# A change to a kernel

A Trainium2 kernel in Tile. Each change is traced through the code before it is run; then its result is given, and at the end why.

## The inputs

From the reference program:

~~~python
kernel_name = 'mk_decoder_postln_d2_seqx_r8_577a51'
~~~

The reference program's inputs, by name, type and shape:

~~~text
x: float32 [8, 256, 128]
ctx_1024: float32 [8, 512, 128]
L0_attn_ln_att_g: float32 [128]
L0_attn_ln_att_b: float32 [128]
L0_attn_ln_ffn_g: float32 [128]
L0_attn_ln_ffn_b: float32 [128]
L0_attn_att_time_decay: float32 [128]
L0_attn_att_time_first: float32 [128]
L0_attn_att_mix_k: float32 [128]
L0_attn_att_mix_v: float32 [128]
L0_attn_att_mix_r: float32 [128]
L0_attn_att_wk: float32 [128, 128]
L0_attn_att_wv: float32 [128, 128]
L0_attn_att_wr: float32 [128, 128]
L0_attn_att_wo: float32 [128, 128]
L0_attn_ffn_mix_k: float32 [128]
L0_attn_ffn_mix_r: float32 [128]
L0_attn_ffn_wk: float32 [128, 512]
L0_attn_ffn_wv: float32 [512, 128]
L0_attn_ffn_wr: float32 [128, 128]
L0_xattn_q_w: float32 [128, 128]
L0_xattn_k_w: float32 [128, 128]
L0_xattn_norm_w: float32 [128]
L0_xattn_gate_w: float32 [128, 128]
L0_xattn_gate_b: float32 [128]
L0_ffn_Wr: float32 [8, 128]
L0_ffn_W1: float32 [8, 128, 512]
L0_ffn_b1: float32 [8, 512]
L0_ffn_Wo: float32 [512, 128]
L0_ffn_bo: float32 [128]
L0_ffn_gamma: float32 [128]
L0_ffn_beta: float32 [128]
L1_attn_W_attn: float32 [128, 384]
L1_attn_b_attn: float32 [384]
L1_attn_W_proj: float32 [128, 128]
L1_attn_b_proj: float32 [128]
L1_xattn_Wq: float32 [1024, 128]
L1_xattn_bq: float32 [1024]
L1_xattn_Wk: float32 [1024, 128]
L1_xattn_bk: float32 [1024]
L1_xattn_Wv: float32 [1024, 128]
L1_xattn_bv: float32 [1024]
L1_xattn_Wo: float32 [128, 1024]
L1_ffn_Wr: float32 [128, 8]
L1_ffn_br: float32 [8]
L1_ffn_W1: float32 [8, 128, 512]
L1_ffn_b1: float32 [8, 512]
L1_ffn_W2: float32 [8, 512, 128]
L1_ffn_b2: float32 [8, 128]
~~~

## The kernel

This version passes the check below.

~~~python
import math
from contextlib import ExitStack
import concourse.bass as bass
import concourse.tile as tile
from concourse import mybir
F32 = mybir.dt.float32
AF = mybir.ActivationFunctionType
ALU = mybir.AluOpType
AX = mybir.AxisListType
PSUM = bass.MemoryType.PSUM
P = 128
B, S, D = 8, 256, 128
SC = 512
NT = B * S // P
NC = SC // P
FF = 512
NF = FF // P
NE = 8
CAP = max(1, int(S / NE * 1.25))
HD1 = 8
NSTR = 8
HD2 = 64
NQ = 8
NEG = -1.0e30
UNDERFLOW = -87.3366
START = -1.0e38
COLS = "g_att b_att g_ffn b_ffn decay first mix_k mix_v mix_r fmix_k fmix_r s_bq s_bk".split()
BQ, BK, BV, B1 = len(COLS), len(COLS) + NQ, len(COLS) + 2 * NQ, len(COLS) + 3 * NQ
NCOL = B1 + NE * NF
ROWS = "norm_w gate_b bo gamma beta s_bv s_bproj br".split()
NROW = (len(ROWS) - 1) * D + NE
CONSTS = (
    ("ident", P), ("causal", P), ("upper", P), ("ones", P), ("strided", P), ("sub", 4), ("slot", CAP), ("ramp", NE),
)
NCONST = sum(n for _, n in CONSTS)
def spread(ap, axis, n):
    ap = ap.unsqueeze(axis)
    shape = list(ap.shape)
    shape[axis] = n
    return ap.to_broadcast(shape)
class Decoder:
    def __init__(self, ctx: ExitStack, tc: tile.TileContext, a: dict, out: bass.AP):
        self.tc, self.nc, self.a, self.out = tc, tc.nc, a, out
        nc = self.nc
        self.const = ctx.enter_context(tc.tile_pool(name="const", bufs=1))
        self.small = ctx.enter_context(tc.tile_pool(name="small", bufs=4))
        self.cst = self.load(self.const, a["consts"], [P, NCONST], "cst")
        at = 0
        for name, n in CONSTS:
            setattr(self, name, self.cst[:, at : at + n])
            at += n
        self.X = self.tile(self.const, [P, NT, D], "X")
        xr = a["x"].rearrange("b (j p) d -> p (b j) d", p=P)
        for g in range(4):
            nc.sync.dma_start(out=self.X[:, 4 * g : 4 * g + 4, :], in_=xr[:, 4 * g : 4 * g + 4, :])
        self.cols = self.load(self.const, a["cols"], [P, NCOL], "cols", nc.scalar)
        self.rows = self.load(self.const, a["rows"].partition_broadcast(P), [P, NROW], "rows", nc.scalar)
        self.mhalf = self.tile(self.const, [P, NT], "mhalf")
        nc.gpsimd.memset(self.mhalf, -0.5)
        self.negw = self.tile(self.const, [P, 1], "negw")
        nc.scalar.activation(self.negw, self.col("decay"), AF.Exp)
        nc.vector.tensor_scalar_mul(self.negw, self.negw, -1.0)
        self.scale1, self.scale2 = 1.0 / math.sqrt(HD1), 1.0 / math.sqrt(HD2)
        self.bq1 = self.tile(self.const, [P, 1], "bq1")
        nc.vector.tensor_scalar_mul(self.bq1, self.col("s_bq"), self.scale1)
        self.bq2 = self.tile(self.const, [P, NQ], "bq2")
        nc.vector.tensor_scalar_mul(self.bq2, self.cols[:, BQ : BQ + NQ], self.scale2)
    def load_first_layer(self, w):
        a, nc, load = self.a, self.nc, self.load
        self.wk, self.wv, self.wr, self.wo = (
            load(w, a[n], [D, D], n) for n in ("att_wk", "att_wv", "att_wr", "att_wo")
        )
        self.fwk = load(w, a["ffn_wk"], [D, FF], "ffn_wk")
        self.fwr = load(w, a["ffn_wr"], [D, D], "ffn_wr")
        self.fwv = load(w, a["ffn_wv"].rearrange("(c p) d -> p c d", p=P), [P, NF, D], "ffn_wv")
        self.q_w = load(w, a["q_w"], [D, D], "q_w")
        self.k_w = load(w, a["k_w"], [D, D], "k_w")
        self.gate_wT = load(w, a["gate_wT"], [D, D], "gate_wT")
        self.ctxN = self.tile(w, [P, B * NC, D], "ctxN")
        cr = a["ctx"].rearrange("b (j p) d -> p (b j) d", p=P)
        for g in range(4):
            at = slice(2 * SC * g, 2 * SC * (g + 1))
            nc.sync.dma_start(out=self.ctxT[:, at], in_=a["ctxT"][:, at])
            at = slice(2 * NC * g, 2 * NC * (g + 1))
            nc.sync.dma_start(out=self.ctxN[:, at, :], in_=cr[:, at, :])
        self.m_wrT = load(w, a["m_wrT"], [D, NE], "m_wrT")
        self.m_b1 = load(w, a["m_b1"], [NE, FF], "m_b1")
        self.m_w1 = load(w, a["m_w1"].rearrange("e h f -> h e f"), [D, NE, FF], "m_w1")
        self.m_wo = load(w, a["m_wo"].rearrange("(c p) d -> p c d", p=P), [P, NF, D], "m_wo")
    def load_second_layer(self, w):
        a, load, q = self.a, self.load, self.nc.gpsimd
        self.w_attn = load(w, a["w_attn"], [D, 3 * D], "w_attn", q)
        self.w_proj = load(w, a["w_proj"], [D, D], "w_proj", q)
        self.wqT = load(w, a["wqT"], [D, NQ * P], "wqT", q)
        self.wkT = load(w, a["wkT"], [D, NQ * P], "wkT", q)
        self.wvT = load(w, a["wvT"], [D, NQ * P], "wvT", q)
        self.xwoT = load(w, a["xwoT"].rearrange("(c p) d -> p c d", p=P), [P, NQ, D], "xwoT", q)
        self.f_wr = load(w, a["f_wr"], [D, NE], "f_wr", q)
        self.f_b2 = load(w, a["f_b2"], [NE, D], "f_b2", q)
    def load_last_experts(self, w):
        a, load, q = self.a, self.load, self.nc.gpsimd
        self.f_w1 = load(w, a["f_w1"].rearrange("e h f -> h e f"), [D, NE, FF], "f_w1", q)
        self.f_w2 = load(w, a["f_w2"].rearrange("e (c p) d -> p e c d", p=P), [P, NE, NF, D], "f_w2", q)
    def run(self):
        tc = self.tc
        with tc.tile_pool(name="w1", bufs=1) as w1:
            self.ctxT = self.tile(w1, [P, B * SC], "ctxT")
            with tc.tile_pool(name="w0", bufs=1) as w0:
                self.load_first_layer(w0)
                self.load_second_layer(w1)
                self.rwkv()
                self.gated_attention()
                self.top1_experts()
            with tc.tile_pool(name="w2", bufs=1) as w2:
                self.load_last_experts(w2)
                self.sparse_attention()
                self.cross_attention()
                self.top2_experts()
    def tile(self, pool, shape, name, bufs=None):
        return pool.tile(shape, F32, tag=name, name=name, bufs=bufs)
    def load(self, pool, src, shape, name, queue=None):
        t = self.tile(pool, shape, name)
        (queue or self.nc.sync).dma_start(out=t, in_=src)
        return t
    def col(self, name):
        at = COLS.index(name)
        return self.cols[:, at : at + 1]
    def row(self, name, n=D):
        at = ROWS.index(name) * D
        return self.rows[:, at : at + n]
    def mm(self, out, lhsT, rhs, start=True, stop=True):
        self.nc.tensor.matmul(out, lhsT=lhsT, rhs=rhs, start=start, stop=stop)
    def flip(self, out, in_):
        self.nc.tensor.transpose(out, in_, self.ident)
    def rsqrt(self, out, in_, n, mul, eps):
        t = self.tile(self.small, [P, NT], "rsq")
        self.nc.gpsimd.tensor_scalar(t[:, :n], in_, mul, eps, ALU.mult, ALU.add)
        self.nc.gpsimd.tensor_tensor(out, t[:, :n], self.mhalf[:, :n], ALU.pow)
    def normalize(self, out, in_, n, eps):
        nc = self.nc
        mv = self.tile(self.small, [P, NT, 2], "mv")
        for j in range(n):
            st = self.tile(self.small, [P, 6], "bnst")
            nc.vector.bn_stats(st, in_[:, j, :])
            nc.vector.bn_aggr(mv[:, j, :], st)
        rstd = self.tile(self.small, [P, NT], "rstd")
        self.rsqrt(rstd[:, :n], mv[:, :n, 1], n, 1.0, eps)
        for j in range(n):
            nc.vector.tensor_scalar(
                out[:, j, :], in_[:, j, :], mv[:, j, 0:1], rstd[:, j : j + 1], ALU.subtract, ALU.mult
            )
    def first_of(self, out, hit, n):
        nc = self.nc
        at = self.tile(self.small, [P, NT, NE], "first_at", 2)[:, :n, :]
        nc.vector.tensor_tensor(at, hit, spread(self.ramp, 1, n), ALU.mult)
        top = self.tile(self.small, [P, NT], "first_top", 2)[:, :n]
        nc.vector.tensor_reduce(top, at, AX.X, ALU.max)
        nc.vector.tensor_tensor(out, at, spread(top, 2, NE), ALU.is_equal)
    @staticmethod
    def overlapped(items, first, second, ahead=1):
        pending = []
        for item in items:
            pending.append((*item, first(*item)))
            if len(pending) > ahead:
                second(*pending.pop(0))
        for got in pending:
            second(*got)
    def shifted(self, pool, ps, src, gain, bias):
        nc = self.nc
        xh = self.tile(pool, [P, 4, D], "xh", 2)
        self.normalize(xh, src, 4, 1e-5)
        pt = self.tile(ps, [P, 4, P], "tr", 2)
        for j in range(4):
            self.flip(pt[:, j, :], xh[:, j, :])
        h = self.tile(pool, [P, 2, S + 1], "h", 2)
        nc.vector.memset(h[:, :, 0:1], 0.0)
        nc.scalar.activation(
            h[:, :, 1:], pt.rearrange("p (b j) t -> p b (j t)", b=2), AF.Identity, bias=self.col(bias), scale=self.col(gain)
        )
        d = self.tile(pool, [P, 2, S], "hd", 2)
        nc.vector.tensor_tensor(d, h[:, :, 1:], h[:, :, :S], ALU.subtract)
        return h[:, :, :S], d
    def mixed(self, pool, before, d, mix):
        m = self.tile(pool, [P, 2, S], mix, 2)
        self.nc.vector.scalar_tensor_tensor(m, d, self.col(mix), before, ALU.mult, ALU.add)
        return m.rearrange("p b t -> p (b t)")
    def rwkv(self):
        nc, tc, X = self.nc, self.tc, self.X
        N = 2 * S
        with tc.tile_pool(name="rw", bufs=1) as keep, tc.tile_pool(name="rp", bufs=2, space=PSUM) as ps:
            kT, vT, rT = (self.tile(keep, [P, B, S], n) for n in ("kT", "vT", "rT"))
            X1 = self.tile(keep, [P, NT, D], "X1")
            with tc.tile_pool(name="rt", bufs=2) as pool:
                for g in range(4):
                    at = slice(2 * g, 2 * g + 2)
                    before, d = self.shifted(pool, ps, X[:, 4 * g : 4 * g + 4, :], "g_att", "b_att")
                    for w, mix, dst in ((self.wk, "mix_k", kT), (self.wv, "mix_v", vT), (self.wr, "mix_r", rT)):
                        pm = self.tile(ps, [P, N], "pm")
                        self.mm(pm, w, self.mixed(pool, before, d, mix))
                        dst = dst[:, at, :].rearrange("p b t -> p (b t)")
                        if mix == "mix_r":
                            nc.scalar.activation(dst, pm, AF.Sigmoid)
                        else:
                            nc.scalar.copy(dst, pm)
                u = self.col("first")
                for g in range(4):
                    at = slice(2 * g, 2 * g + 2)
                    k, v = kT[:, at, :], vT[:, at, :]
                    o, p, q = (self.tile(pool, [P, 2, S + 1], n) for n in ("o", "p", "q"))
                    nc.gpsimd.memset(o[:, :, 0:1], START)
                    nc.gpsimd.memset(p[:, :, 0:1], 0.0)
                    nc.gpsimd.memset(q[:, :, 0:1], 0.0)
                    for b in range(2):
                        nc.vector.tensor_tensor_scan(
                            o[:, b, 1:], self.negw.to_broadcast([P, S]), k[:, b, :], START, ALU.add, ALU.max
                        )
                    was = o[:, :, :S]
                    e = self.tile(pool, [P, 4, 2, S], "e")
                    no = self.tile(pool, [P, 2, S], "no")
                    nc.vector.scalar_tensor_tensor(e[:, 0], was, self.negw, o[:, :, 1:], ALU.add, ALU.subtract)
                    nc.gpsimd.tensor_tensor(e[:, 1], k, o[:, :, 1:], ALU.subtract)
                    nc.vector.scalar_tensor_tensor(no, k, u, was, ALU.add, ALU.max)
                    nc.gpsimd.tensor_tensor(e[:, 2], was, no, ALU.subtract)
                    nc.vector.scalar_tensor_tensor(e[:, 3], k, u, no, ALU.add, ALU.subtract)
                    ef = e.rearrange("p f b t -> p (f b t)")
                    nc.scalar.activation(ef, ef, AF.Exp)
                    a2, b2, a1, b1 = (e[:, i] for i in range(4))
                    bv = self.tile(pool, [P, 2, S], "bv")
                    nc.gpsimd.tensor_tensor(bv, b2, v, ALU.mult)
                    for b in range(2):
                        nc.vector.tensor_tensor_scan(p[:, b, 1:], a2[:, b, :], bv[:, b, :], 0.0, ALU.mult, ALU.add)
                        nc.vector.tensor_tensor_scan(q[:, b, 1:], a2[:, b, :], b2[:, b, :], 0.0, ALU.mult, ALU.add)
                    num = self.tile(pool, [P, 2, S], "num")
                    den = self.tile(pool, [P, 2, S], "den")
                    nc.gpsimd.tensor_tensor(bv, b1, v, ALU.mult)
                    nc.vector.tensor_tensor(num, a1, p[:, :, :S], ALU.mult)
                    nc.vector.tensor_tensor(num, num, bv, ALU.add)
                    nc.gpsimd.tensor_tensor(den, a1, q[:, :, :S], ALU.mult)
                    nc.gpsimd.tensor_tensor(den, den, b1, ALU.add)
                    nc.vector.reciprocal(den, den)
                    nc.vector.tensor_tensor(num, num, den, ALU.mult)
                    nc.vector.tensor_tensor(num, num, rT[:, at, :], ALU.mult)
                    rw = num.rearrange("p b t -> p (b t)")
                    pa = self.tile(ps, [P, 4, D], "pt")
                    for j in range(4):
                        self.mm(pa[:, j, :], rw[:, P * j : P * (j + 1)], self.wo)
                    at = slice(4 * g, 4 * g + 4)
                    nc.vector.tensor_tensor(X1[:, at, :], X[:, at, :], pa, ALU.add)
            with tc.tile_pool(name="rf", bufs=2) as pool:
                for g in range(4):
                    at = slice(4 * g, 4 * g + 4)
                    before, d = self.shifted(pool, ps, X1[:, at, :], "g_ffn", "b_ffn")
                    mk = self.mixed(pool, before, d, "fmix_k")
                    mr = self.mixed(pool, before, d, "fmix_r")
                    kf = self.tile(pool, [P, NF, N], "kf")
                    for c in range(NF):
                        pm = self.tile(ps, [P, N], "pm")
                        self.mm(pm, self.fwk[:, P * c : P * (c + 1)], mk)
                        kr = self.tile(pool, [P, N], "kr")
                        nc.scalar.activation(kr, pm, AF.Relu)
                        nc.gpsimd.tensor_tensor(kf[:, c, :], kr, kr, ALU.mult)
                    pr = self.tile(ps, [P, 4, D], "pt")
                    for j in range(4):
                        self.mm(pr[:, j, :], mr[:, P * j : P * (j + 1)], self.fwr)
                    rf = self.tile(pool, [P, 4, D], "rf")
                    nc.scalar.activation(rf, pr, AF.Sigmoid)
                    pv = self.tile(ps, [P, 4, D], "pt")
                    for j in range(4):
                        for c in range(NF):
                            self.mm(pv[:, j, :], kf[:, c, P * j : P * (j + 1)], self.fwv[:, c, :], c == 0, c == NF - 1)
                    y = self.tile(pool, [P, 4, D], "y")
                    nc.gpsimd.tensor_tensor(y, X[:, at, :], X1[:, at, :], ALU.add)
                    nc.vector.tensor_tensor(rf, rf, pv, ALU.mult)
                    nc.vector.tensor_tensor(y, y, rf, ALU.add)
                    self.normalize(X[:, at, :], y, 4, 1e-5)
    def gated_attention(self):
        nc, tc, X = self.nc, self.tc, self.X
        scale = 1.0 / math.sqrt(D)
        with tc.tile_pool(name="ga", bufs=1) as keep, tc.tile_pool(name="gt", bufs=2) as pool:
            normed = self.tile(keep, [P, NT, D], "normed")
            alpha = self.tile(keep, [P, NT, D], "alpha")
            nT = self.tile(keep, [P, B * S], "nT")
            qT = self.tile(keep, [P, B * S], "qT")
            with tc.tile_pool(name="gp", bufs=2, space=PSUM) as ps:
                pq = self.tile(ps, [P, S], "pq")
                self.mm(pq[:, :D], self.q_w, self.k_w)
                qk = self.tile(keep, [D, D], "qk")
                nc.vector.tensor_copy(qk, pq[:, :D])
                for b in range(B):
                    at, cols = slice(2 * b, 2 * b + 2), slice(S * b, S * (b + 1))
                    ss = self.tile(self.small, [P, 2], "ss")
                    for j in range(2):
                        sq = self.tile(pool, [P, D], "sq")
                        nc.scalar.activation(sq, X[:, 2 * b + j, :], AF.Square, accum_out=ss[:, j : j + 1])
                    rs = self.tile(self.small, [P, 2], "rs")
                    self.rsqrt(rs, ss, 2, 1.0 / D, 1e-6)
                    pt = self.tile(ps, [P, 4, P], "tr")
                    for j in range(2):
                        i = 2 * b + j
                        nc.vector.scalar_tensor_tensor(
                            normed[:, i, :], X[:, i, :], rs[:, j : j + 1], self.row("norm_w"), ALU.mult, ALU.mult
                        )
                        self.flip(pt[:, j, :], X[:, i, :])
                    for j in range(2):
                        self.flip(pt[:, 2 + j, :], normed[:, 2 * b + j, :])
                    xT = self.tile(pool, [P, 2, P], "xT")
                    nc.scalar.copy(xT, pt[:, 0:2, :])
                    nc.vector.tensor_copy(nT[:, cols], pt[:, 2:4, :].rearrange("p j t -> p (j t)"))
                    pg = self.tile(ps, [P, 2, D], "pg")
                    for j in range(2):
                        self.mm(pg[:, j, :], xT[:, j, :], self.gate_wT)
                    nc.vector.tensor_tensor(alpha[:, at, :], pg, spread(self.row("gate_b"), 1, 2), ALU.add)
                    nc.scalar.activation(alpha[:, at, :], alpha[:, at, :], AF.Sigmoid)
                    pq = self.tile(ps, [P, S], "pq")
                    self.mm(pq, qk, nT[:, cols])
                    nc.scalar.mul(qT[:, cols], pq, scale)
            with tc.tile_pool(name="gs", bufs=2, space=PSUM) as ps:
                y = {}
                def weigh(b, j):
                    own = P * (j + 1)
                    W, query = SC + own, qT[:, S * b + P * j : S * b + own]
                    sc = self.tile(ps, [P, 2 * SC], "sc")
                    self.mm(sc[:, :SC], query, self.ctxT[:, SC * b : SC * (b + 1)])
                    self.mm(sc[:, SC:W], query, nT[:, S * b : S * b + own])
                    nc.vector.tensor_tensor(sc[:, W - P : W], sc[:, W - P : W], self.causal, ALU.add)
                    nm = self.tile(self.small, [P, 1], "g_nm")
                    nc.vector.tensor_reduce(nm, sc[:, :W], AX.X, ALU.max, negate=True)
                    pr = self.tile(pool, [P, SC + S], "pr")
                    sm = self.tile(self.small, [P, 1], "g_sm")
                    nc.scalar.activation(pr[:, :W], sc[:, :W], AF.Exp, bias=nm, accum_out=sm)
                    rd = self.tile(self.small, [P, 1], "g_rd")
                    nc.vector.reciprocal(rd, sm)
                    return pr, rd
                def gather(b, j, got):
                    pr, rd = got
                    i, last = 2 * b + j, NC + j
                    prT = self.tile(pool, [P, NC + 2, P], "prT")
                    t1 = self.tile(ps, [P, 4, P], "t1")
                    for c in range(NC):
                        self.flip(t1[:, c, :], pr[:, P * c : P * (c + 1)])
                    nc.scalar.copy(prT[:, :NC, :], t1)
                    t2 = self.tile(ps, [P, 2, P], "t2", 1)
                    for c in range(j + 1):
                        self.flip(t2[:, c, :], pr[:, SC + P * c : SC + P * (c + 1)])
                    nc.vector.tensor_copy(prT[:, NC : last + 1, :], t2[:, : j + 1, :])
                    ph = self.tile(ps, [P, D], "ph", 1)
                    for c in range(last + 1):
                        value = self.ctxN[:, NC * b + c, :] if c < NC else normed[:, 2 * b + c - NC, :]
                        self.mm(ph, prT[:, c, :], value, c == 0, c == last)
                    if j == 0:
                        y[b] = self.tile(pool, [P, 2, D], "y")
                    d = self.tile(pool, [P, D], "d")
                    nc.vector.scalar_tensor_tensor(d, ph, rd, X[:, i, :], ALU.mult, ALU.subtract)
                    nc.gpsimd.tensor_tensor(d, d, alpha[:, i, :], ALU.mult)
                    nc.vector.scalar_tensor_tensor(y[b][:, j, :], X[:, i, :], 2.0, d, ALU.mult, ALU.add)
                    if j:
                        self.normalize(X[:, 2 * b : 2 * b + 2, :], y[b], 2, 1e-5)
                self.overlapped([(b, j) for b in range(B) for j in range(2)], weigh, gather)
    def top1_experts(self):
        nc, tc, X = self.nc, self.tc, self.X
        N = 4 * P
        with tc.tile_pool(name="mt", bufs=2) as pool, tc.tile_pool(name="mp", bufs=2, space=PSUM) as ps:
            def route(g):
                pt = self.tile(ps, [P, 4, P], "tr")
                for j in range(4):
                    self.flip(pt[:, j, :], X[:, 4 * g + j, :])
                xT = self.tile(pool, [P, 4, P], "xT")
                nc.scalar.copy(xT, pt)
                pl = self.tile(ps, [P, 4, NE], "misc")
                for j in range(4):
                    self.mm(pl[:, j, :], xT[:, j, :], self.m_wrT)
                top = self.tile(self.small, [P, 4], "m_top")
                nc.vector.tensor_reduce(top, pl, AX.X, ALU.max)
                hit = self.tile(self.small, [P, 4, NE], "m_hit")
                nc.vector.tensor_tensor(hit, pl, spread(top, 2, NE), ALU.is_equal)
                mask = self.tile(self.small, [P, 4, NE], "m_mask")
                self.first_of(mask, hit, 4)
                pmk = self.tile(ps, [NE, 4, P], "misc")
                for j in range(4):
                    self.flip(pmk[:, j, :], mask[:, j, :])
                maskT = self.tile(pool, [NE, 4, P], "maskT")
                nc.vector.tensor_copy(maskT, pmk)
                xeT = self.tile(pool, [P, NE, 4, P], "xeT")
                for j in range(4):
                    xe = self.tile(pool, [P, NE, D], "xe")
                    nc.vector.tensor_tensor(
                        xe, spread(X[:, 4 * g + j, :], 1, NE), spread(mask[:, j, :], 2, D), ALU.mult
                    )
                    for h in range(2):
                        pt = self.tile(ps, [P, 4, P], "tr")
                        for e in range(4):
                            self.flip(pt[:, e, :], xe[:, 4 * h + e, :])
                        put = nc.scalar.copy if h else nc.vector.tensor_copy
                        put(xeT[:, 4 * h : 4 * h + 4, j, :], pt)
                return maskT, xeT
            def work(g, got):
                maskT, xeT = got
                at = slice(4 * g, 4 * g + 4)
                inter = self.tile(pool, [P, NF, N], "inter")
                for c in range(NF):
                    cut = slice(P * c, P * (c + 1))
                    ph = self.tile(ps, [P, N], "ph")
                    self.mm(ph, self.m_b1[:, cut], maskT.rearrange("p j t -> p (j t)"), True, False)
                    for e in range(NE):
                        self.mm(ph, self.m_w1[:, e, cut], xeT[:, e].rearrange("p j t -> p (j t)"), False, e == NE - 1)
                    nc.scalar.activation(inter[:, c, :], ph, AF.Gelu)
                po = self.tile(ps, [P, 4, D], "po")
                for j in range(4):
                    for c in range(NF):
                        self.mm(po[:, j, :], inter[:, c, P * j : P * (j + 1)], self.m_wo[:, c, :], c == 0, c == NF - 1)
                y = self.tile(pool, [P, 4, D], "y")
                nc.gpsimd.tensor_tensor(y, X[:, at, :], spread(self.row("bo"), 1, 4), ALU.add)
                nc.vector.tensor_tensor(y, y, po, ALU.add)
                z = self.tile(pool, [P, 4, D], "z")
                self.normalize(z, y, 4, 1e-12)
                nc.gpsimd.tensor_tensor(z, z, spread(self.row("gamma"), 1, 4), ALU.mult)
                nc.gpsimd.tensor_tensor(y, X[:, at, :], spread(self.row("beta"), 1, 4), ALU.add)
                nc.vector.tensor_tensor(y, y, z, ALU.add)
                self.normalize(X[:, at, :], y, 4, 1e-5)
            self.overlapped([(g,) for g in range(4)], route, work)
    def sparse_attention(self):
        nc, tc, X = self.nc, self.tc, self.X
        first = P - NSTR
        with tc.tile_pool(name="st", bufs=2) as pool, tc.tile_pool(name="sp", bufs=1, space=PSUM) as ps:
            made = {}
            def project(b):
                pt = self.tile(ps, [P, 4, P], "tr", 2)
                for j in range(2):
                    self.flip(pt[:, j, :], X[:, 2 * b + j, :])
                xT = self.tile(pool, [P, S], "xT")
                nc.scalar.copy(xT, pt[:, 0:2, :].rearrange("p j t -> p (j t)"))
                pq = self.tile(ps, [P, 2, S], "tr", 2)
                for n in range(2):
                    self.mm(pq[:, n, :], self.w_attn[:, D * n : D * (n + 1)], xT)
                qT = self.tile(pool, [P, S], "qT")
                nc.scalar.activation(qT, pq[:, 0, :], AF.Identity, bias=self.bq1, scale=self.scale1)
                kT = self.tile(pool, [P, 4, S], "kT")
                for v in range(4):
                    nc.vector.tensor_scalar(
                        kT[:, v, :], pq[:, 1, :], self.col("s_bk"), self.sub[:, v : v + 1], ALU.add, ALU.mult
                    )
                wv = self.w_attn[:, 2 * D : 3 * D]
                pv = self.tile(ps, [P, 3, D], "misc")
                for j in range(2):
                    self.mm(pv[:, j, :], xT[:, P * j : P * (j + 1)], wv)
                xs = self.tile(pool, [P, 4, NSTR], "xs")
                nc.gpsimd.tensor_copy(xs, spread(xT[:, first:P], 1, 4))
                self.mm(pv[:32, 2, :], xs.rearrange("p v k -> p (v k)"), wv)
                val = self.tile(pool, [P, 2, D], "val")
                nc.vector.tensor_tensor(val, pv[:, 0:2, :], spread(self.row("s_bv"), 1, 2), ALU.add)
                vals = self.tile(pool, [32, D], "vals")
                nc.vector.tensor_tensor(vals, pv[:32, 2, :], self.row("s_bv")[:32], ALU.add)
                nc.vector.tensor_tensor(vals, vals, self.strided[:32], ALU.mult)
                made[b] = qT, kT, val, vals, self.tile(pool, [P, 2, D], "o")
            def weigh(b, j, i):
                if (j, i) == (0, 0):
                    project(b)
                qT, kT = made[b][:2]
                if i == 0:
                    made[b, j] = self.tile(self.small, [P, 16], "s_sm")
                sm = made[b, j]
                own, ch = slice(P * j, P * (j + 1)), slice(32 * i, 32 * (i + 1))
                W = P + NSTR * j
                s = self.tile(pool, [P, 4, P + NSTR], "s", 4)
                p0 = self.tile(ps, [P, 4, P], "p0", 2)
                self.mm(p0, qT[ch, own], kT[ch, :, own])
                nc.vector.tensor_tensor(s[:, :, :P], p0, spread(self.causal, 1, 4), ALU.add)
                if j:
                    p1 = self.tile(ps, [P, 4, NSTR], "p1")
                    self.mm(p1, qT[ch, own], kT[ch, :, first:P])
                    nc.vector.tensor_copy(s[:, :, P:], p1)
                nm = self.tile(self.small, [P, 4], "s_nm")
                nc.vector.tensor_reduce(nm, s[:, :, :W], AX.X, ALU.max, negate=True)
                for v in range(4):
                    nc.scalar.activation(
                        s[:, v, :W], s[:, v, :W], AF.Exp, bias=nm[:, v : v + 1],
                        accum_out=sm[:, 4 * i + v : 4 * i + v + 1],
                    )
                return s
            def gather(b, j, i, s):
                _, _, val, vals, o = made[b]
                ch = slice(32 * i, 32 * (i + 1))
                if i == 0:
                    made["po"] = self.tile(ps, [P, D], "po")
                po = made["po"]
                if j:
                    p1 = self.tile(ps, [32, P], "p1")
                    ss = self.tile(pool, [P, 4, NSTR], "ss")
                    nc.vector.tensor_copy(ss, s[:, :, P:])
                    self.flip(p1, ss.rearrange("p v k -> p (v k)"))
                    ssT = self.tile(pool, [32, P], "ssT")
                    nc.vector.tensor_copy(ssT, p1)
                pt = self.tile(ps, [P, 4, P], "tr", 2)
                for v in range(4):
                    self.flip(pt[:, v, :], s[:, v, :P])
                sT = self.tile(pool, [P, 4, P], "sT")
                nc.vector.tensor_copy(sT, pt)
                if j:
                    self.mm(po[:, ch], ssT, vals[:, ch], True, False)
                for v in range(4):
                    h = slice(32 * i + HD1 * v, 32 * i + HD1 * (v + 1))
                    self.mm(po[:, h], sT[:, v, :], val[:, j, h], not j, not j or v == 3)
                if i < 3:
                    return
                rd = self.tile(self.small, [P, 16], "s_rd")
                nc.vector.reciprocal(rd, made.pop((b, j)))
                nc.vector.tensor_tensor(
                    o[:, j, :].rearrange("p (h d) -> p h d", d=HD1),
                    po.rearrange("p (h d) -> p h d", d=HD1),
                    spread(rd, 2, HD1),
                    ALU.mult,
                )
                if j:
                    finish(b, o)
            def finish(b, o):
                pt = self.tile(ps, [P, 4, P], "tr", 2)
                for j in range(2):
                    self.flip(pt[:, j, :], o[:, j, :])
                oT = self.tile(pool, [P, 2, P], "oT")
                nc.scalar.copy(oT, pt[:, 0:2, :])
                pj = self.tile(ps, [P, 2, D], "misc")
                for j in range(2):
                    self.mm(pj[:, j, :], oT[:, j, :], self.w_proj)
                at = slice(2 * b, 2 * b + 2)
                y = self.tile(pool, [P, 2, D], "y")
                nc.gpsimd.tensor_tensor(y, X[:, at, :], spread(self.row("s_bproj"), 1, 2), ALU.add)
                nc.vector.tensor_tensor(y, y, pj, ALU.add)
                self.normalize(X[:, at, :], y, 2, 1e-5)
            self.overlapped([(b, j, i) for b in range(B) for j in range(2) for i in range(4)], weigh, gather, 2)
    def cross_attention(self):
        nc, tc, X = self.nc, self.tc, self.X
        with tc.tile_pool(name="cb", bufs=2) as big, tc.tile_pool(name="ct", bufs=2) as pool, tc.tile_pool(
            name="cp", bufs=2, space=PSUM
        ) as ps:
            made = {}
            def queries(b):
                pt = self.tile(ps, [P, 4, P], "tr")
                for j in range(2):
                    self.flip(pt[:, j, :], X[:, 2 * b + j, :])
                xT = self.tile(pool, [P, S], "xT")
                nc.scalar.copy(xT, pt[:, 0:2, :].rearrange("p j t -> p (j t)"))
                kT = self.tile(big, [P, NQ, SC], "kT")
                val = self.tile(big, [P, NC, NQ * P], "val")
                qT = self.tile(big, [P, NQ, S], "qT")
                made[b] = xT, qT, kT, val
            def project(b, c):
                xT, qT, kT, val = made[b]
                memory = self.ctxT[:, SC * b : SC * (b + 1)]
                pk = self.tile(ps, [P, SC], "pj", 1)
                self.mm(pk, self.wkT[:, P * c : P * (c + 1)], memory)
                nc.vector.tensor_scalar_add(kT[:, c, :], pk, self.cols[:, BK + c : BK + c + 1])
                n, half = c // 2, slice(SC * (c % 2), SC * (c % 2 + 1))
                pv = self.tile(ps, [P, SC], "pj", 1)
                self.mm(pv, memory[:, P * n : P * (n + 1)], self.wvT[:, half])
                nc.scalar.copy(val[:, n, half], pv)
                pq = self.tile(ps, [P, S], "pj", 1)
                self.mm(pq, self.wqT[:, P * c : P * (c + 1)], xT)
                nc.scalar.activation(qT[:, c, :], pq, AF.Identity, bias=self.bq2[:, c : c + 1], scale=self.scale2)
            def weigh(b, c):
                _, qT, kT, _ = made[b]
                got = []
                for j in range(2):
                    sc = self.tile(ps, [P, 2, SC], "sc")
                    for h in range(2):
                        ch = slice(HD2 * h, HD2 * (h + 1))
                        self.mm(sc[:, h, :], qT[ch, c, P * j : P * (j + 1)], kT[ch, c, :])
                    nm = self.tile(self.small, [P, 2], "c_nm")
                    nc.vector.tensor_reduce(nm, sc, AX.X, ALU.max, negate=True)
                    pr = self.tile(pool, [P, 2, SC], "pr", 4)
                    sm = self.tile(self.small, [P, 2], "c_sm")
                    rd = self.tile(self.small, [P, 2], "c_rd")
                    for h in range(2):
                        nc.scalar.activation(
                            pr[:, h, :], sc[:, h, :], AF.Exp, bias=nm[:, h : h + 1], accum_out=sm[:, h : h + 1]
                        )
                    nc.vector.reciprocal(rd, sm)
                    for h in range(2):
                        nc.gpsimd.tensor_scalar_mul(pr[:, h, :], pr[:, h, :], rd[:, h : h + 1])
                    got.append(pr)
                if c == 0 and b + 1 < B:
                    queries(b + 1)
                if b + 1 < B:
                    project(b + 1, c)
                return got
            def gather(b, c, got):
                if c == 0:
                    made["cT"] = self.tile(big, [P, NQ, S], "cT", 1)
                cT, val = made["cT"], made[b][3]
                prT = [self.tile(pool, [P, NC, S], "prT", 3) for _ in range(2)]
                for j in range(2):
                    for h in range(2):
                        pt = self.tile(ps, [P, 4, P], "tr")
                        for n in range(NC):
                            self.flip(pt[:, n, :], got[j][:, h, P * n : P * (n + 1)])
                        put = nc.scalar.copy if h else nc.vector.tensor_copy
                        put(prT[h][:, :, P * j : P * (j + 1)], pt)
                pc = self.tile(ps, [P, 2, S], "pc", 1)
                for n in range(NC):
                    for h in range(2):
                        at = P * c + HD2 * h
                        self.mm(
                            pc[HD2 * h : HD2 * (h + 1), 0, :], val[:, n, at : at + HD2], prT[h][:, n, :],
                            n == 0, n == NC - 1,
                        )
                nc.scalar.activation(cT[:, c, :], pc[:, 0, :], AF.Identity, bias=self.cols[:, BV + c : BV + c + 1])
                if c == NQ - 1:
                    finish(b, cT)
            def finish(b, cT):
                po = self.tile(ps, [P, 2, S], "pc", 1)
                po = po.rearrange("p a (j d) -> p (a j) d", d=D)[:, 0:2, :]
                for j in range(2):
                    for c in range(NQ):
                        self.mm(po[:, j, :], cT[:, c, P * j : P * (j + 1)], self.xwoT[:, c, :], c == 0, c == NQ - 1)
                at = slice(2 * b, 2 * b + 2)
                y = self.tile(pool, [P, 2, D], "y")
                nc.vector.tensor_tensor(y, X[:, at, :], po, ALU.add)
                self.normalize(X[:, at, :], y, 2, 1e-5)
            queries(0)
            for c in range(NQ):
                project(0, c)
            self.overlapped([(b, c) for b in range(B) for c in range(NQ)], weigh, gather)
    def top2_experts(self):
        nc, tc, X = self.nc, self.tc, self.X
        NS = NE * CAP
        M = B * CAP
        cuts = [(n, min(3 * CAP, NS - n)) for n in range(0, NS, 3 * CAP)]
        with tc.tile_pool(name="tk", bufs=1) as keep, tc.tile_pool(name="tt", bufs=2) as pool:
            big = [P, NT, NE]
            gateT = self.tile(keep, [NE, NT, P], "gateT")
            bufT = self.tile(keep, [P, NE, B, CAP], "bufT")
            yT = self.tile(keep, [P, B, NE, CAP], "yT")
            backT = self.tile(keep, [3 * CAP, NT, 3, P], "backT")
            with tc.tile_pool(name="tp", bufs=2, space=PSUM) as ps:
                pl = self.tile(ps, big, "pl", 1)
                for g in range(4):
                    pt = self.tile(ps, [P, 4, P], "tr")
                    for j in range(4):
                        self.flip(pt[:, j, :], X[:, 4 * g + j, :])
                    xT = self.tile(pool, [P, 4, P], "xT")
                    nc.scalar.copy(xT, pt)
                    for j in range(4):
                        self.mm(pl[:, 4 * g + j, :], xT[:, j, :], self.f_wr)
                z, prob, hit, one, sel, pos, keeps, gate = (
                    self.tile(keep, big, n) for n in ("z", "prob", "hit", "one", "sel", "pos", "keeps", "gate")
                )
                top = self.tile(keep, [P, NT], "t_top")
                nc.vector.tensor_tensor(z, pl, spread(self.row("br", NE), 1, NT), ALU.add)
                nc.vector.tensor_reduce(top, z, AX.X, ALU.max)
                nc.vector.tensor_tensor(z, z, spread(top, 2, NE), ALU.subtract)
                nc.scalar.activation(prob, z, AF.Exp)
                sm = self.tile(keep, [P, NT], "t_sm")
                nc.vector.tensor_reduce(sm, prob, AX.X, ALU.add)
                nc.vector.reciprocal(sm, sm)
                nc.vector.tensor_tensor(prob, prob, spread(sm, 2, NE), ALU.mult)
                nc.vector.tensor_scalar_max(z, z, UNDERFLOW)
                nc.vector.tensor_scalar(hit, z, 0.0, None, ALU.is_equal)
                self.first_of(one, hit, NT)
                nc.vector.scalar_tensor_tensor(z, one, NEG, z, ALU.mult, ALU.add)
                nc.vector.tensor_reduce(top, z, AX.X, ALU.max)
                nc.vector.tensor_tensor(hit, z, spread(top, 2, NE), ALU.is_equal)
                self.first_of(sel, hit, NT)
                nc.vector.tensor_tensor(sel, sel, one, ALU.add)
                pp = self.tile(ps, [P, 2, B, NE], "pp", 1)
                halves = sel.rearrange("p (b j) e -> p j b e", j=2)
                self.mm(pp[:, 0], self.upper, halves[:, 0])
                self.mm(pp[:, 1], self.upper, halves[:, 1], True, False)
                self.mm(pp[:, 1], self.ones, halves[:, 0], False, True)
                nc.vector.tensor_copy(pos, pp.rearrange("p j b e -> p b j e"))
                nc.vector.tensor_scalar(keeps, pos, float(CAP), None, ALU.is_lt)
                nc.vector.tensor_tensor(keeps, keeps, sel, ALU.mult)
                nc.vector.tensor_tensor(gate, prob, keeps, ALU.mult)
                nc.vector.scalar_tensor_tensor(pos, pos, 1.0, keeps, ALU.add, ALU.mult)
                nc.vector.tensor_scalar_add(pos, pos, -1.0)
                for b in range(B):
                    pb = self.tile(ps, [P, NE, CAP], "pb")
                    pg = self.tile(ps, [NE, 2, P], "tr")
                    for j in range(2):
                        i = 2 * b + j
                        put = self.tile(pool, [P, NE, CAP], "put")
                        nc.vector.tensor_tensor(
                            put, spread(self.slot, 1, NE), spread(pos[:, i, :], 2, CAP), ALU.is_equal
                        )
                        self.mm(pb, X[:, i, :], put, j == 0, j == 1)
                        back = self.tile(pool, [P, NE, CAP], "back")
                        nc.gpsimd.tensor_tensor(back, put, spread(gate[:, i, :], 2, CAP), ALU.mult)
                        back = back.rearrange("p e s -> p (e s)")
                        pt = self.tile(ps, [P, 4, P], "tr")
                        for n, (lo, w) in enumerate(cuts):
                            self.flip(pt[:w, n, :], back[:, lo : lo + w])
                        nc.scalar.copy(backT[:, i, 0:2, :], pt[: 3 * CAP, 0:2, :])
                        w = cuts[2][1]
                        nc.vector.tensor_copy(backT[:w, i, 2, :], pt[:w, 2, :])
                        self.flip(pg[:, j, :], gate[:, i, :])
                    nc.vector.tensor_copy(gateT[:, 2 * b : 2 * b + 2, :], pg)
                    nc.scalar.copy(bufT[:, :, b, :], pb)
            with tc.tile_pool(name="te", bufs=2, space=PSUM) as ps:
                for e in range(NE):
                    h = self.tile(pool, [P, NF, M], "h")
                    for c in range(NF):
                        ph = self.tile(ps, [P, M], "ph")
                        self.mm(ph, self.f_w1[:, e, P * c : P * (c + 1)], bufT[:, e].rearrange("p b s -> p (b s)"))
                        at = B1 + NF * e + c
                        nc.scalar.activation(h[:, c, :], ph, AF.Relu, bias=self.cols[:, at : at + 1])
                    py = self.tile(ps, [P, B, CAP], "py")
                    for c in range(NF):
                        self.mm(py, self.f_w2[:, e, c, :], h[:, c, :], c == 0, c == NF - 1)
                    nc.vector.tensor_copy(yT[:, :, e, :], py)
                for b in range(B):
                    slots = yT[:, b].rearrange("p e s -> p (e s)")
                    pt = self.tile(ps, [P, 3, D], "tr")
                    for n, (lo, w) in enumerate(cuts):
                        self.flip(pt[:w, n, :], slots[:, lo : lo + w])
                    ys = self.tile(pool, [3 * CAP, 3, D], "ys")
                    nc.scalar.copy(ys[:, 0:2, :], pt[: 3 * CAP, 0:2, :])
                    w = cuts[2][1]
                    nc.vector.tensor_copy(ys[:w, 2, :], pt[:w, 2, :])
                    po = self.tile(ps, [P, 2, D], "po")
                    for j in range(2):
                        i = 2 * b + j
                        self.mm(po[:, j, :], gateT[:, i, :], self.f_b2, True, False)
                        for n, (_, w) in enumerate(cuts):
                            self.mm(po[:, j, :], backT[:w, i, n, :], ys[:w, n, :], False, n == 2)
                    y = self.tile(pool, [P, 2, D], "y")
                    nc.vector.tensor_tensor(y, X[:, 2 * b : 2 * b + 2, :], po, ALU.add)
                    last = self.tile(pool, [P, 2, D], "last")
                    self.normalize(last, y, 2, 1e-5)
                    nc.sync.dma_start(out=self.out[b].rearrange("(j p) d -> p j d", p=P), in_=last)
def constants():
    import numpy as np
    p = np.arange(P)[:, None]
    f = np.arange(P)[None, :]
    parts = {
        "ident": p == f,
        "causal": np.where(f <= p, 0.0, NEG),
        "upper": p < f,
        "ones": np.ones((P, P)),
        "strided": (p // NSTR) % 4 == (f // HD1) % 4,
        "sub": (p // HD1) % 4 == np.arange(4)[None, :],
        "slot": np.broadcast_to(np.arange(CAP), (P, CAP)),
        "ramp": np.broadcast_to(np.arange(NE, 0, -1), (P, NE)),
    }
    return np.concatenate([parts[name].astype(np.float32) for name, _ in CONSTS], axis=1)
def laid_out(i):
    import numpy as np
    a0, x0, m0, a1, x1, m1 = (
        lambda name, at=at: np.asarray(i[at + name])
        for at in ("L0_attn_", "L0_xattn_", "L0_ffn_", "L1_attn_", "L1_xattn_", "L1_ffn_")
    )
    mix = [a0(n) for n in "att_mix_k att_mix_v att_mix_r ffn_mix_k ffn_mix_r".split()]
    norms = [a0(n) for n in "ln_att_g ln_att_b ln_ffn_g ln_ffn_b att_time_decay att_time_first".split()]
    b_attn = a1("b_attn").reshape(3, D)
    cols = [*norms, *mix, b_attn[0], b_attn[1]]
    cols = [v[None] for v in cols] + [x1(n).reshape(NQ, P) for n in ("bq", "bk", "bv")] + [m1("b1").reshape(NE * NF, P)]
    rows = [x0("norm_w"), x0("gate_b"), m0("bo"), m0("gamma"), m0("beta"), b_attn[2], a1("b_proj"), m1("br")]
    ctx = np.asarray(i["ctx_1024"])
    got = {
        "x": np.asarray(i["x"]),
        "ctx": ctx,
        "ctxT": ctx.reshape(B * SC, D).T,
        "consts": constants(),
        "cols": np.concatenate(cols, axis=0).T,
        "rows": np.concatenate(rows),
        "q_w": x0("q_w"),
        "k_w": x0("k_w"),
        "gate_wT": x0("gate_w").T,
        "m_wrT": m0("Wr").T,
        "m_b1": m0("b1"),
        "m_w1": m0("W1"),
        "m_wo": m0("Wo"),
        "w_attn": a1("W_attn"),
        "w_proj": a1("W_proj"),
        "wqT": x1("Wq").T,
        "wkT": x1("Wk").T,
        "wvT": x1("Wv").T,
        "xwoT": x1("Wo").T,
        "f_wr": m1("Wr"),
        "f_b2": m1("b2"),
        "f_w1": m1("W1"),
        "f_w2": m1("W2"),
    }
    got |= {n: a0(n) for n in "att_wk att_wv att_wr att_wo ffn_wk ffn_wv ffn_wr".split()}
    return {n: np.ascontiguousarray(v) for n, v in got.items()}
def kernel(**inputs):
    import concourse.bacc as bacc
    from concourse.bass_utils import run_bass_kernel_spmd
    nc = bacc.Bacc("TRN2", target_bir_lowering=False, num_devices=1)
    arrays, aps = {}, {}
    for name, v in laid_out(inputs).items():
        arrays[f"in_{name}_dram"] = v
        aps[name] = nc.dram_tensor(f"in_{name}_dram", v.shape, mybir.dt.from_np(v.dtype), kind="ExternalInput").ap()
    out = nc.dram_tensor("out_dram", (B, S, D), F32, kind="ExternalOutput").ap()
    with tile.TileContext(nc) as tc, ExitStack() as ctx:
        Decoder(ctx, tc, aps, out).run()
    r = run_bass_kernel_spmd(nc, [arrays], core_ids=[0])
    return r.results[0]["out_dram"]
~~~

## The check

Each version is built for the chip and then run in the instruction-level simulator with its race detector on. The run must end, and the outputs must be finite and agree with the reference within bounds. A version can fail by a data race, a semaphore race, a deadlock, NaN or inf, wrong values, a read of memory that it has not written, or a refusal by the build. The simulator fills memory that was never written with NaN and refuses most reads of bytes that still belong to an earlier tile. Tile gives a tile its slot at its first write; tiles of one tag take their slots in the order in which the code first writes them, while other ready work may be reordered; a deadlock over slots is found when the kernel is built.

## Change 1, to the kernel above

~~~diff
--- before.py
+++ after.py
@@ -533,7 +533,7 @@
             name="cp", bufs=2, space=PSUM
         ) as ps:
             made = {}
-            def queries(b):
+            def begin(b):
                 pt = self.tile(ps, [P, 4, P], "tr")
                 for j in range(2):
                     self.flip(pt[:, j, :], X[:, 2 * b + j, :])
@@ -543,19 +543,24 @@
                 val = self.tile(big, [P, NC, NQ * P], "val")
                 qT = self.tile(big, [P, NQ, S], "qT")
                 made[b] = xT, qT, kT, val
-            def project(b, c):
+            def project(b, c, what):
+                if b == B:
+                    return
                 xT, qT, kT, val = made[b]
                 memory = self.ctxT[:, SC * b : SC * (b + 1)]
-                pk = self.tile(ps, [P, SC], "pj", 1)
-                self.mm(pk, self.wkT[:, P * c : P * (c + 1)], memory)
-                nc.vector.tensor_scalar_add(kT[:, c, :], pk, self.cols[:, BK + c : BK + c + 1])
-                n, half = c // 2, slice(SC * (c % 2), SC * (c % 2 + 1))
-                pv = self.tile(ps, [P, SC], "pj", 1)
-                self.mm(pv, memory[:, P * n : P * (n + 1)], self.wvT[:, half])
-                nc.scalar.copy(val[:, n, half], pv)
-                pq = self.tile(ps, [P, S], "pj", 1)
-                self.mm(pq, self.wqT[:, P * c : P * (c + 1)], xT)
-                nc.scalar.activation(qT[:, c, :], pq, AF.Identity, bias=self.bq2[:, c : c + 1], scale=self.scale2)
+                ps1 = self.tile(ps, [P, SC], "pj", 1)
+                if what == "k":
+                    self.mm(ps1, self.wkT[:, P * c : P * (c + 1)], memory)
+                    nc.vector.tensor_scalar_add(kT[:, c, :], ps1, self.cols[:, BK + c : BK + c + 1])
+                elif what == "v":
+                    n, half = c // 2, slice(SC * (c % 2), SC * (c % 2 + 1))
+                    self.mm(ps1, memory[:, P * n : P * (n + 1)], self.wvT[:, half])
+                    nc.scalar.copy(val[:, n, half], ps1)
+                else:
+                    self.mm(ps1[:, :S], self.wqT[:, P * c : P * (c + 1)], xT)
+                    nc.scalar.activation(
+                        qT[:, c, :], ps1[:, :S], AF.Identity, bias=self.bq2[:, c : c + 1], scale=self.scale2
+                    )
             def weigh(b, c):
                 _, qT, kT, _ = made[b]
                 got = []
@@ -577,12 +582,11 @@
                     for h in range(2):
                         nc.gpsimd.tensor_scalar_mul(pr[:, h, :], pr[:, h, :], rd[:, h : h + 1])
                     got.append(pr)
-                if c == 0 and b + 1 < B:
-                    queries(b + 1)
-                if b + 1 < B:
-                    project(b + 1, c)
                 return got
             def gather(b, c, got):
+                if c == 0 and b + 1 < B:
+                    begin(b + 1)
+                project(b + 1, c, "v")
                 if c == 0:
                     made["cT"] = self.tile(big, [P, NQ, S], "cT", 1)
                 cT, val = made["cT"], made[b][3]
@@ -594,20 +598,20 @@
                             self.flip(pt[:, n, :], got[j][:, h, P * n : P * (n + 1)])
                         put = nc.scalar.copy if h else nc.vector.tensor_copy
                         put(prT[h][:, :, P * j : P * (j + 1)], pt)
-                pc = self.tile(ps, [P, 2, S], "pc", 1)
+                    project(b + 1, c, "k" if j else "q")
+                pc = self.tile(ps, [P, S], "pc", 1)
                 for n in range(NC):
                     for h in range(2):
                         at = P * c + HD2 * h
                         self.mm(
-                            pc[HD2 * h : HD2 * (h + 1), 0, :], val[:, n, at : at + HD2], prT[h][:, n, :],
+                            pc[HD2 * h : HD2 * (h + 1), :], val[:, n, at : at + HD2], prT[h][:, n, :],
                             n == 0, n == NC - 1,
                         )
-                nc.scalar.activation(cT[:, c, :], pc[:, 0, :], AF.Identity, bias=self.cols[:, BV + c : BV + c + 1])
+                nc.scalar.activation(cT[:, c, :], pc, AF.Identity, bias=self.cols[:, BV + c : BV + c + 1])
                 if c == NQ - 1:
                     finish(b, cT)
             def finish(b, cT):
-                po = self.tile(ps, [P, 2, S], "pc", 1)
-                po = po.rearrange("p a (j d) -> p (a j) d", d=D)[:, 0:2, :]
+                po = self.tile(ps, [P, 2, D], "pc", 1)
                 for j in range(2):
                     for c in range(NQ):
                         self.mm(po[:, j, :], cT[:, c, P * j : P * (j + 1)], self.xwoT[:, c, :], c == 0, c == NQ - 1)
@@ -615,10 +619,12 @@
                 y = self.tile(pool, [P, 2, D], "y")
                 nc.vector.tensor_tensor(y, X[:, at, :], po, ALU.add)
                 self.normalize(X[:, at, :], y, 2, 1e-5)
-            queries(0)
-            for c in range(NQ):
-                project(0, c)
-            self.overlapped([(b, c) for b in range(B) for c in range(NQ)], weigh, gather)
+            with tc.manual_schedule(engines={mybir.EngineType.PE}):
+                begin(0)
+                for c in range(NQ):
+                    for what in "kvq":
+                        project(0, c, what)
+                self.overlapped([(b, c) for b in range(B) for c in range(NQ)], weigh, gather)
     def top2_experts(self):
         nc, tc, X = self.nc, self.tc, self.X
         NS = NE * CAP
~~~

### Trace

**Step 1. The diff, hunk by hunk.**
- `queries(b)` becomes `begin(b)` with the same body: PSUM tag "tr", SBUF tags "xT", "kT", "val" and "qT".
- `project(b, c)` becomes `project(b, c, what)`: one "pj" tile `ps1` of [P, SC] per call, with branches "k", "v" and query, and an early return at `b == B`.
- `weigh` loses its `queries(b + 1)` and `project(b + 1, c)` calls.
- `gather` now calls `begin(b + 1)` at c == 0 and `project(b + 1, c, "v")` at its top. A further `project` call follows each j of the transpose loop.
- The "pc" tile becomes [P, S], and its matmul output and the ScalarE read lose one index.
- `finish` takes "pc" as [P, 2, D] with no rearrange.
- The driver now sits inside `tc.manual_schedule(engines={mybir.EngineType.PE})`.

**Step 2. Names and membership.** Is any call left under an old name? `queries` was called in `weigh` and in the driver. The first call is removed and the second is `begin(0)`. `weigh` unpacks `_, qT, kT, _ = made[b]`, which still matches the four-tuple `xT, qT, kT, val`. `gather` reads `made[b][3]`, which is val. Nothing is left over.

**Step 3. Order of calls.** `overlapped` with ahead=1 gives weigh(0,0), weigh(0,1), gather(0,0), weigh(0,2), gather(0,1), and so on. At the batch edge it gives weigh(0,7), gather(0,6), weigh(1,0), gather(0,7), weigh(1,1), gather(1,0).

Is `made[1]` present when weigh(1,0) runs? It is set in gather(0,0), seven gathers earlier. Does weigh(1,0) read written bytes? It reads `qT[ch, 0, ...]` and `kT[ch, 0, :]`, both projected in gather(0,0). In general weigh(b+1,c) comes after gather(b,c). The tightest case is c=7: gather(0,7) is followed by weigh(1,1), and weigh(1,7) comes far later. Every operand has a writer.

**Step 4. Coverage of the projections.** The new line `project(b + 1, c, "k" if j else "q")` sits at the depth of `for h`, inside `for j`. It therefore runs once with "q" (j=0) and once with "k" (j=1). The "v" call precedes the loop.

For c=0 the value piece is n=0, half 0:512. For c=3 it is n=1, half 512:1024. For c=7 it is n=3, half 512:1024. All eight pieces of [4, 1024] are filled by the end of gather(b,7). The first reader of val[b+1] is gather(b+1,0), which comes later. For batch 0, the prologue loops "kvq" over all c. For b=7, `project(8, ...)` returns before `made[8]` is looked up, and `begin` is guarded by `b + 1 < B`. Coverage is complete.

**Step 5. Slots of the "big" pool, two each for kT, val and qT.** Could batch 2 overwrite batch 0 too early? `begin(2)` and the first writes of batch 2 are in gather(1,0).
- kT[0] and qT[0] were last read by weigh(0,7).
- val[0] was last read by the pc matmuls of gather(0,7), which precede gather(1,0).

The new tiles wait on matmuls that stand earlier in the PE order, so the fixed order cannot place a waiter before its releaser. "xT" has two slots. xT[0] was last read by the prologue query projection at c=7, before xT[2]. "cT" has one slot, and its batch 1 write in gather(1,0) follows the reads of finish(0), also earlier on PE.

**Step 6. Deadlock under a pinned PE order.** The question is whether the head of the PE queue can wait for something behind it.
- "pj", one bank: each `ps1` is freed by one VectorE or ScalarE read, directly after its matmul. Those reads write kT, val or qT, whose slots are covered in step 5.
- "tr", two banks: in gather the order is four flips, copy, four flips, copy, query projection, then the same with the key projection. Each copy writes prT. "prT" has three slots and two are taken per gather. Gather g+1 needs a slot freed by gather g's pc matmuls, which are earlier on PE.
- "sc", two slots of two banks: the matmuls of weigh(g+1) need the Exp of weigh(g). That Exp writes "pr", which has four slots, two per weigh. Its slots come from weigh(g-2), read by the flips of gather(g-2). In code order gather(g-2) precedes weigh(g), so those flips are already ahead.
- "pc", one bank: gather(b+1,0) needs the `po` of finish(b) read by the VectorE add into "y". "y" is freed by `normalize`, which has no PE work.

The first writes of "tr", "pj", "sc" and "pc" are all on PE, so pinned order and slot order coincide. The small tags c_nm, c_sm and c_rd have four slots and are released by ScalarE, VectorE or GpSimd work on the same weigh. No cycle appears.

**Step 7. PSUM space and groups.** Banks: "tr" 2, "pj" 1, "sc" 2 × 2 = 4, "pc" 1, total 8 of 8. The narrower pc is 1 KiB and still pads to one bank.

Do the two interleaved accumulation groups in pc clear each other? h=0 writes partitions 0–63 and h=1 writes 64–127. The Trainium skill's PSUM page makes the cleared zone the bank times the quadrants written, and groups in different quadrants are independent. All four matmuls of each h then accumulate correctly.

In `finish`, j=1 starts only after j=0 has completed its eight matmuls. Its first clears bits but not data, so `po[:, 0, :]` survives. Both halves are written before `nc.vector.tensor_tensor(y, X[:, at, :], po, ALU.add)`.

**Step 8. Collisions.** The 64-row score matmuls of h=0 and h=1 go to separate banks, since each [SC] row is 2 KiB. Do the new neighbours add a row-tile clash? A score matmul in "sc" may now stand beside a "pj", "tr" or "pc" matmul, but those occupy other banks. The column halves of pc share a bank through different column tiles, which the Trainium skill's PSUM page permits. Cross-engine access to one bank is ordered by the tile dependencies.

**Step 9. Shapes and operands.** The query branch writes `ps1[:, :S]` from a 128×128 weight and xT [P, 256], and the activation reads the same 256 columns, so no unwritten column is read. The key and value branches fill all 512. `pc` [P, 256] matches `cT[:, c, :]`. `po` [P, 2, 128] matches the slice of X. SBUF allocations are unchanged in size.

**Step 10. X.** `begin(b+1)` flips X blocks 2b+2 and 2b+3. `finish` rewrites only its own batch's blocks. For batch 1, gather(0,0) reads blocks 2–3 and finish(1) writes them much later, with the dependence tracked. Moving the call later in the code does not cross that write.

**Step 11. The scheduling context.** `tc.manual_schedule` and its `engines` argument are defined outside the printed code. Taken as keeping PE in written order, steps 5 and 6 show that order to be feasible.

**Step 12. Weighing.** No fault was found. The riskiest new access is the write of val[b+1] into the slot of val[b-1]. It is closed by `project(b + 1, c, "v")` standing at the top of gather(b, c), after the pc matmuls of gather(b-1,7). The remaining doubt is the pinned PE order meeting the builder's slot handling. The forecast is a pass.

Verdict before the run: it passes the check (chance of passing: 86 in 100).

### Result

The version passed the check. It also gave the right result on a Trainium2 chip.

## Why change 1 passed

A near version deadlocked:

~~~text
DeadlockException: Deadlock detected!
Tile val_5417 (needed by I-5421, InstTensorCopy from kernel.py::558) is waiting for a slot of tag 'val' (without tag= or offset=, a tile's tag is its name) of pool 'cb' (bufs=2); all of that tag's slots are held by val_4770, val_4876.
Tile pj_5436 (needed by I-5437, InstMatmult from kernel.py::132) is waiting for a slot of tag 'pj' (without tag= or offset=, a tile's tag is its name) of pool 'cp' (bufs=1); all of that tag's slots are held by pj_5419.
If the tiles on a line above must be live at the same time, raise bufs= for their tag or give some of them another tag.
  line 808, in kernel: with tile.TileContext(nc) as tc, ExitStack() as ctx:
~~~

From that version to this one:

~~~diff
--- before.py
+++ after.py
@@ -583,9 +583,9 @@
                         nc.gpsimd.tensor_scalar_mul(pr[:, h, :], pr[:, h, :], rd[:, h : h + 1])
                     got.append(pr)
+                return got
+            def gather(b, c, got):
                 if c == 0 and b + 1 < B:
                     begin(b + 1)
                 project(b + 1, c, "v")
-                return got
-            def gather(b, c, got, ahead):
                 if c == 0:
                     made["cT"] = self.tile(big, [P, NQ, S], "cT", 1)
@@ -599,5 +599,5 @@
                         put = nc.scalar.copy if h else nc.vector.tensor_copy
                         put(prT[h][:, :, P * j : P * (j + 1)], pt)
-                    project(*ahead, "k" if j else "q")
+                    project(b + 1, c, "k" if j else "q")
                 pc = self.tile(ps, [P, S], "pc", 1)
                 for n in range(NC):
@@ -625,15 +625,5 @@
                     for what in "kvq":
                         project(0, c, what)
-                units = [(b, c) for b in range(B) for c in range(NQ)]
-                last = None
-                for b, c in units:
-                    got = weigh(b, c)
-                    if last:
-                        gather(*last, (b + 1, c))
-                    elif b + 1 < B:
-                        for what in "qk":
-                            project(b + 1, c, what)
-                    last = b, c, got
-                gather(*last, (B, 0))
+                self.overlapped([(b, c) for b in range(B) for c in range(NQ)], weigh, gather)
     def top2_experts(self):
         nc, tc, X = self.nc, self.tc, self.X
~~~

The riskiest place is the reuse of the two `val` slots while the PE order is pinned. In this version `begin(b + 1)` and `project(b + 1, c, "v")` stand at the top of `gather`. The first write of batch 2's `val` therefore comes in gather(1,0), after the pc matmuls of gather(0,7), the last readers of batch 0's `val`.

The near version had those calls at the end of `weigh`, and weigh(1,0) precedes gather(0,7). The copy of batch 2's value piece then waited for a slot: `val_5417` against `val_4770, val_4876`. That copy is what frees `pj_5419`. The next "pj" matmul, `I-5437`, waited for it. It is likely the "q" projection inside gather(0,7), from `project(*ahead, "k" if j else "q")`. The pc matmuls that would free batch 0's `val` stand behind it in the pinned order, which closes the cycle.

The kernel before the change also projected in `weigh`, but there PE was not pinned, so the ready flips and pc matmuls of gather(0,7) could go first. The deciding rule is slot release at the last read against a fixed engine order. It comes from the code and the message. That `manual_schedule` pins PE is inferred from its argument and this message.

The trace in hindsight. Steps 5 and 6 decided it: they place the new `val` writer behind gather(0,7) and show that each awaited PE release lies earlier in PE order. Step 3 is false in "The tightest case is c=7": weigh(1,c) follows gather(0,c) through gather(0,6+c) in the running count, seven gathers for every c. Step 11 rested on the unprinted `manual_schedule`. The pass settles that the builder accepts this pinned order; the chip run separately gave the right result.

To carry over. When an engine's order is pinned and a producer for a later batch moves, check that the last reader of the slot it reuses stands earlier on that engine. Include the case where the slot's writer also holds a one-slot PSUM tag that the next pinned matmul needs.
